# A change to a kernel

A Trainium2 kernel in raw Bass. Each change is traced through the code before it is run; then its result is given, and at the end why.

## The inputs

From the reference program:

~~~python
kernel_name = 'mk_adaln_d1_jaxref_r8_f7d8bc'
~~~

The reference program's inputs, by name, type and shape:

~~~text
L0_attn_x: float32 [16, 512, 128]
L0_attn_Win: float32 [128, 256]
L0_attn_bin_: float32 [256]
L0_attn_Bp: float32 [256, 16]
L0_attn_Cp: float32 [16, 256]
L0_attn_Dp: float32 [256]
L0_attn_Wout: float32 [256, 128]
L0_attn_bout: float32 [128]
L0_ffn_Wr: float32 [128, 8]
L0_ffn_br: float32 [8]
L0_ffn_W1: float32 [8, 128, 512]
L0_ffn_b1: float32 [8, 512]
L0_ffn_g1: float32 [8, 512]
L0_ffn_be1: float32 [8, 512]
L0_ffn_W2: float32 [8, 512, 128]
L0_ffn_b2: float32 [8, 128]
L0_ffn_g2: float32 [8, 128]
L0_ffn_be2: float32 [8, 128]
L0_c: float32 [16, 128]
L0_wmod: float32 [128, 768]
~~~

## The kernel

This version passes the check below. Parts that the changes do not touch are left out, as marked.

~~~python
from contextlib import ExitStack
import concourse.bass as bass
from concourse import mybir
def adaln_ssm_moe_kernel(nc, x_in, win_in, bin_in, bp_in, cp_in, dp_in, wout_in, bout_in, wr_in, br_in,
                         w1_in, b1_in, g1_in, be1_in, w2_in, b2_in, g2_in, be2_in, c_in, wmod_in, out):
    F32, F32R, BF16 = mybir.dt.float32, mybir.dt.float32r, mybir.dt.bfloat16
    I32, U32 = mybir.dt.int32, mybir.dt.uint32
    ALU = mybir.AluOpType
    ACT = mybir.ActivationFunctionType
    AX = mybir.AxisListType.X
    B, L, D = x_in.shape
    P = 128
    J = L // P
    T = B * L
    NT = T // P
    DI, NS = bp_in.shape
    CI = DI // P
    E, _, F = w1_in.shape
    CF = F // P
    TOPK = 2
    EPS = 1e-5
    DECAY = 0.9
    REGION = T + P
    EXPERT_TILES = TOPK * NT + E
    SPARE = E * REGION
    NSPARE = EXPERT_TILES - TOPK * NT
    ROW = D + 2
    NOWHERE = 65536.0
# ... lines 29 to 31 left out
    rows_d = nc.dram_tensor("expert_rows", (SPARE + NSPARE * P, ROW), F32, kind="Internal").ap()
    results_d = nc.dram_tensor("expert_results", (TOPK * T, D), F32, kind="Internal").ap()
    results_v = results_d.rearrange("(n p k) d -> p n (k d)", p=P, k=TOPK)
    gates_d = nc.dram_tensor("gate_b_rows", (1, B * D), F32, kind="Internal").ap()
    with ExitStack() as ctx:
        def sb(name, shape, dt=F32):
            return ctx.enter_context(nc.sbuf_tensor(name, shape, dt))
        def sem(name):
            return ctx.enter_context(nc.semaphore(name))
        bank = [ctx.enter_context(nc.psum_tensor(f"bank{n}", [P, 512], F32)) for n in range(8)]
        X = sb("X", [P, NT, D])
        W1 = sb("W1", [P, E, F])
        W2 = sb("W2", [P, E * CF, D])
        c2 = sb("c2", [P, E, D])
        g2 = sb("g2", [P, E, D])
        be2 = sb("be2", [P, E, D])
        gb_rows = sb("gb_rows", [P, B, D])
        win = sb("win", [P, DI])
# ... lines 50 to 54 left out
        wmod = sb("wmod", [P, 6 * D])
# ... lines 56 to 86 left out
        before = sb("before", [P, P], BF16)
# ... lines 88 to 103 left out
        st = [sb(f"st_{q}", [P, 2 * J, 6]) for q in range(2)]
        mv = [sb(f"mv_{q}", [P, 2 * J, 2]) for q in range(2)]
# ... lines 106 to 128 left out
        ones_e = sb("ones_e", [P, E])
        jump = sb("jump", [P, E])
        it_i = sb("it_i", [P, EXPERT_TILES], I32)
        it_f = sb("it_f", [P, EXPERT_TILES])
        past = sb("past", [P, E, EXPERT_TILES])
        hop = sb("hop", [P, E, EXPERT_TILES])
        tile_e = sb("tile_e", [P, EXPERT_TILES])
        tile_hop = sb("tile_hop", [P, EXPERT_TILES])
        tile_ei = sb("tile_ei", [P, EXPERT_TILES], I32)
        tile_row = sb("tile_row", [P, EXPERT_TILES], I32)
        hrow = [sb(f"hrow_{q}", [P, ROW]) for q in range(2)]
        h3T = [sb(f"h3T_{q}", [P, P]) for q in range(2)]
        r = h1T
        rT = h2T
        stf = [sb(f"stf_{q}", [P, 6]) for q in range(2)]
        mve = [sb(f"mve_{q}", [P, 2, 2]) for q in range(2)]
        sde = [sb(f"sde_{q}", [P, 2]) for q in range(2)]
        rse = [sb(f"rse_{q}", [P, 2]) for q in range(2)]
        v0 = [sb(f"v0_{q}", [P, D]) for q in range(2)]
        v = [sb(f"v_{q}", [P, D]) for q in range(2)]
        sty = [sb(f"sty_{q}", [P, 6]) for q in range(2)]
        vg = [sb(f"vg_{q}", [P, D]) for q in range(2)]
        y = [sb(f"y_{q}", [P, D]) for q in range(2)]
        targets = sb("targets", [P, EXPERT_TILES], I32)
        target = [sb(f"target_{q}", [P, 1], I32) for q in range(2)]
        gate = sb("gate", [P, TOPK, NT])
        SLOTS = 4
        y01 = [W1[:, :, :].rearrange("p e f -> p (e f)")[:, n * J * TOPK * D:(n + 1) * J * TOPK * D].rearrange(
            "p (j k) -> p j k", j=J) for n in range(SLOTS)]
        y0g = n1
        ysum = n2
        ygb = [t[:, :].rearrange("p (j d) -> p j d", j=J) for t in scan]
        XL = B // 2
        x_loaded = [sem(f"x_loaded{n}") for n in range(XL)]
        small_loaded = sem("small_loaded")
        mod_loaded = sem("mod_loaded")
        w1_loaded, w2_loaded, gains_loaded, rows_loaded = (
            sem("w1_loaded"), sem("w2_loaded"), sem("gains_loaded"), sem("rows_loaded"))
        b2_loaded = sem("b2_loaded")
        spare_stored = sem("spare_stored")
        pool_consts = sem("pool_consts")
        dve_setup, act_setup, pe_setup = sem("dve_setup"), sem("act_setup"), sem("pe_setup")
        gb_stored, gb_loaded, b1_stored = sem("gb_stored"), sem("gb_loaded"), sem("b1_stored")
        (n1_ready, t1_done, h1T_ready, xi0_done, xi1_done, xi0_ready, xi1_ready, z_done, u_done, skip_ready,
         scan_ready, mix_ready, mix_done) = [sem(n) for n in (
             "n1_ready", "t1_done", "h1T_ready", "xi0_done", "xi1_done", "xi0_ready", "xi1_ready", "z_done",
             "u_done", "skip_ready", "scan_ready", "mix_ready", "mix_done")]
        (x1_ready, n2_ready, t2_done, h2T_ready, back_done, logit_done, rows_ready, logit_ready, best_ready,
         besti_ready, hot_ready, hots_ready, carry_ready, rank_done, place_ready, placed_ready, slot_ready,
         hotsum_ready, ids_ready) = [sem(n) for n in (
             "x1_ready", "n2_ready", "t2_done", "h2T_ready", "back_done", "logit_done", "rows_ready", "logit_ready",
             "best_ready", "besti_ready", "hot_ready", "hots_ready", "carry_ready", "rank_done", "place_ready",
             "placed_ready", "slot_ready", "hotsum_ready", "ids_ready")]
        stats_ready, mv_ready, ve_ready, guess_ready, nm_ready = [sem(n) for n in (
            "stats_ready", "mv_ready", "ve_ready", "guess_ready", "nm_ready")]
        newton = [[sem(f"{what}{n}_ready") for what in ("sq", "hv", "rs")] for n in range(3)]
        spread_ready = sem("spread_ready")
        bias_done, means_done, c2_ready, w2_ready = sem("bias_done"), sem("means_done"), sem("c2_ready"), sem("w2_ready")
        rows_stored = [sem(f"rows_stored{q}") for q in range(2)]
        count_done, table_step, table_ready, padding_stored = (
            sem("count_done"), sem("table_step"), sem("table_ready"), sem("padding_stored"))
        hrow_loaded = [sem(f"hrow_loaded{q}") for q in range(2)]
        (t3_done, h3T_ready, h_done, r_ready, tr_done, rT_ready, y_done, stf_ready, v0_ready, v_ready, sty_ready,
         vg_ready, y_ready, targets_ready, target_ready) = [sem(n) for n in (
             "t3_done", "h3T_ready", "h_done", "r_ready", "tr_done", "rT_ready", "y_done", "stf_ready", "v0_ready",
             "v_ready", "sty_ready", "vg_ready", "y_ready", "targets_ready", "target_ready")]
        mve_ready, sde_ready, rse_ready = sem("mve_ready"), sem("sde_ready"), sem("rse_ready")
        results_stored = [sem(f"results_stored{q}") for q in range(2)]
        gate_ready = sem("gate_ready")
        y01_loaded = [sem(f"y01_loaded{n}") for n in range(SLOTS)]
        y0g_ready, ysum_ready, ygb_ready, o_ready = (
            sem("y0g_ready"), sem("ysum_ready"), sem("ygb_ready"), sem("o_ready"))
        out_stored = sem("out_stored")
        block = ctx.enter_context(nc.Block())
        HALF = EXPERT_TILES // 2
        PER = 16 * J * TOPK
        def on(i, n):
            return not isinstance(i, int) or 0 <= i < n
# ... lines 207 to 209 left out
        def norms(s):
            return slice(0 if on(s - 1, EXPERT_TILES) else 1, 2 if on(s - 4, EXPERT_TILES) else 1)
        def run(engine, step, first, loop, last):
            for s in range(first, loop[0]):
                step(s, s % 2, s // 2)
            with engine.Fori(loop[0] // 2, loop[1] // 2) as pair:
                step(pair * 2, 0, pair)
                step(pair * 2 + 1, 1, pair)
            for s in range(loop[1], last + 1):
                step(s, s % 2, s // 2)
        def run_tiles(name, engine, step, oldest):
            def one(s):
                return lambda k: engine.value_load(tile_ei[0:1, bass.ds(s + k, 1)], min_val=0, max_val=E - 1)
# ... lines 223 to 232 left out
        def tiles(b):
            return bass.ds(b * J, J)
        @block.sync
        def _(sp):
            sp.dma_start(c_sb[:], c_in).then_inc(mod_loaded, 16)
            sp.dma_start(wmod[:], wmod_in).then_inc(mod_loaded, 16)
            NX = NT // XL
            sp.dma_start(X[:, 0:NX, :], x_v[:, 0:NX, :]).then_inc(x_loaded[0], 16)
# ... lines 241 to 243 left out
            sp.dma_start(cp[:], cp_in).then_inc(small_loaded, 16)
            sp.dma_start(bcol[:], bin_in.rearrange("(c p) -> p c", p=P), allow_slow_non_contiguous=True).then_inc(small_loaded, 16)
            sp.dma_start(dcol[:], dp_in.rearrange("(c p) -> p c", p=P), allow_slow_non_contiguous=True).then_inc(small_loaded, 16)
            sp.dma_start(boutc[:], bout_in.rearrange("(p o) -> p o", o=1), allow_slow_non_contiguous=True).then_inc(small_loaded, 16)
            sp.dma_start(wr[:], wr_in).then_inc(small_loaded, 16)
            sp.dma_start(br[:], br_in.rearrange("(o e) -> o e", o=1).broadcast_to([P, E])).then_inc(small_loaded, 16)
            sp.dma_start(g1r[:], g1_in.rearrange("e (c p) -> (e c) p", p=P)).then_inc(gains_loaded, 16)
            sp.dma_start(be1r[:], be1_in.rearrange("e (c p) -> (e c) p", p=P)).then_inc(gains_loaded, 16)
            sp.dma_start(b1f[:], b1_in).then_inc(gains_loaded, 16)
            sp.dma_start(X[:, NX:2 * NX, :], x_v[:, NX:2 * NX, :]).then_inc(x_loaded[1], 16)
            def on_every_partition(src):
                return src.rearrange("(o e) d -> o e d", o=1).broadcast_to([P, E, D])
            sp.dma_start(c2[:], on_every_partition(b2_in)).then_inc(b2_loaded, 16)
            sp.dma_start(W2[:], w2_in.rearrange("e (c p) d -> p (e c) d", p=P)).then_inc(w2_loaded, 16)
            for n in range(2, XL):
                sp.dma_start(X[:, n * NX:(n + 1) * NX, :], x_v[:, n * NX:(n + 1) * NX, :]).then_inc(x_loaded[n], 16)
            sp.dma_start(g2[:], on_every_partition(g2_in)).then_inc(rows_loaded, 16)
            sp.dma_start(be2[:], on_every_partition(be2_in)).then_inc(rows_loaded, 16)
            sp.dma_start(W1[:], w1_in.rearrange("e p f -> p e f")).then_inc(w1_loaded, 16)
            sp.wait_ge(dve_setup, SETUP_GB)
            sp.dma_start(gates_d.rearrange("o (b d) -> (o b) d", b=B), gb_raw[:]).then_inc(gb_stored, 16)
            sp.wait_ge(gb_stored, 16)
            sp.dma_start(gb_rows[:], gates_d.rearrange("o (b d) -> o b d", b=B).broadcast_to([P, B, D])).then_inc(gb_loaded, 16)
            sp.wait_ge(dve_setup, SETUP_END)
            sp.wait_ge(act_setup, 2)
# ... lines 269 to 280 left out
            for q in range(2):
                sp.wait_ge(rows_stored[q], 16 * J * TOPK * (B // 2))
            def load_rows(i, q, first):
                start = sp.value_load(tile_row[0:1, bass.ds(i, 1)], min_val=0, max_val=SPARE + (NSPARE - 1) * P)
                if not first:
                    sp.wait_ge(t3_done, i - 1)
                    sp.wait_ge(targets_ready, i - 1)
                sp.dma_start(hrow[q][:], rows_d[bass.ds(start, P), :]).then_inc(hrow_loaded[q], 16)
# ... lines 289 to 295 left out
            def load_results(b, n):
                sp.dma_start(y01[n], results_v[:, tiles(b), :]).then_inc(y01_loaded[n], 16)
            def store_out(b):
                sp.wait_ge(o_ready, b + 1)
                sp.dma_start(out_v[:, tiles(b), :], X[:, tiles(b), :]).then_inc(out_stored, 16)
# ... lines 301 to 310 left out
            sp.wait_ge(out_stored, 16 * B)
        @block.gpsimd
        def _(pool):
            nc.gpsimd.iota(offs[:], pattern=[[1, P]], base=0, channel_multiplier=-1).then_inc(pool_consts, 1)
            nc.gpsimd.iota(iota_ei[:], pattern=[[1, E]], base=0, channel_multiplier=0).then_inc(pool_consts, 1)
            nc.gpsimd.iota(token_i[:], pattern=[[TOPK * P, NT]], base=0, channel_multiplier=TOPK).then_inc(pool_consts, 1)
            nc.gpsimd.iota(it_i[:], pattern=[[1, EXPERT_TILES]], base=0, channel_multiplier=0).then_inc(pool_consts, 1)
            nc.gpsimd.memset(decay[:], DECAY).then_inc(pool_consts, 1)
            nc.gpsimd.memset(ones[:], 1.0).then_inc(pool_consts, 1)
            pool.wait_ge(pool_consts, 6)
            def store_rows(b, q):
                pool.wait_ge(rows_ready, b + 1)
                pool.wait_ge(ids_ready, b + 1)
                pool.wait_ge(slot_ready, b + 1)
                pool.nop(nofuse=True)
                for j in range(J):
                    for k in range(TOPK):
                        nc.gpsimd.indirect_dma_start(
                            out=rows_d, out_offset=bass.IndirectOffsetOnAxis(ap=slot[q][:, j, k:k + 1], axis=0),
                            in_=rows[q][:, j, :], in_offset=None).then_inc(rows_stored[q], 16)
            with pool.Fori(0, B - 1, 2) as b:
                for q in range(2):
                    store_rows(b + q, q)
            def store_results(i, q, first):
                pool.wait_ge(targets_ready, i + 1)
                if not first:
                    pool.wait_ge(results_stored[q], (i - q) * 8)
                nc.gpsimd.tensor_copy(target[q][:], targets[:, bass.ds(i, 1)]).then_inc(target_ready, 1)
                pool.wait_ge(target_ready, i + 1)
                pool.wait_ge(y_ready, i + 1)
                pool.nop(nofuse=True)
                nc.gpsimd.indirect_dma_start(
                    out=results_d, out_offset=bass.IndirectOffsetOnAxis(ap=target[q][:], axis=0),
                    in_=y[q][:], in_offset=None, bounds_check=TOPK * T - 1, oob_is_err=False,
                ).then_inc(results_stored[q], 16)
# ... lines 346 to 350 left out
            with pool.Fori(0, B // 2) as pair:
                for q in range(2):
                    b = pair * 2 + q
                    pool.wait_ge(ygb_ready, b + 1)
                    nc.gpsimd.tensor_tensor(X[:, tiles(b), :], ygb[q][:], X[:, tiles(b), :], ALU.add).then_inc(o_ready, 1)
        @block.scalar
        def _(act):
            act.wait_ge(mod_loaded, 32)
            nc.scalar.activation(c_act[:], c_sb[:], ACT.Silu).then_inc(act_setup, 1)
            act.wait_ge(gains_loaded, 48)
            act.wait_ge(dve_setup, SETUP_PADDING)
            nc.scalar.activation(b1hi[:], b1f[:], ACT.Copy).then_inc(act_setup, 1)
            nc.scalar.activation(onesr[:], onesf[:], ACT.Copy).then_inc(act_setup, 1)
            act.wait_ge(dve_setup, SETUP_END)
            def normalise(b, dst, x_tiles, rs_, nm_, ready):
                for j in range(J):
                    ins = nc.scalar.activation(dst[:, j:j + 1, :], X[:, bass.ds(b * J + j, 1), :], ACT.Identity,
                                               bias=nm_[:, x_tiles + j:x_tiles + j + 1],
                                               scale=rs_[:, x_tiles + j:x_tiles + j + 1])
                ins.then_inc(ready, 1)
            def mixer_step(s, q, e):
                if on(s - 2, B):
                    act.wait_ge(nm_ready, s + 2)
                    normalise(s - 2, n2[q], 0, rs[1 - q], nm[1 - q], n2_ready)
                if on(s, B):
# ... lines 376 to 383 left out
                if on(s + 1, B):
                    act.wait_ge(nm_ready, s + 2)
                    normalise(s + 1, n1[1 - q], J, rs[1 - q], nm[1 - q], n1_ready)
                if on(s, B):
# ... lines 388 to 390 left out
                if on(s + 1, B):
# ... lines 392 to 398 left out
                    nc.scalar.activation(spread[1 - q][:], column.rearrange("p (c o) -> p c o", o=1).broadcast_to([P, CF, P]),
                                         ACT.Copy).then_inc(spread_ready, 1)
                if on(s - 2, B):
                    act.wait_ge(back_done, s - 1)
                    if on(s - 4, B):
                        act.wait_ge(rows_stored[q], (s - 2 - q) * (PER // 2))
                    nc.scalar.activation(rows[q][:, :, 0:D], bank[6][:].rearrange("p (j d) -> p j d", j=J),
                                         ACT.Copy).then_inc(rows_ready, 1)
            run(act, mixer_step, FIRST1, LOOP1, LAST1)
            def expert_step(s, q, _):
                if on(s + 1, EXPERT_TILES):
                    act.wait_ge(t3_done, s + 2)
                    nc.scalar.activation(h3T[1 - q][:], bank[0][:, 0:P], ACT.Copy).then_inc(h3T_ready, 1)
                if on(s, EXPERT_TILES):
                    act.wait_ge(h_done, s + 1)
                    nc.scalar.activation(r[q][:], bank[1 + q][:], ACT.Relu).then_inc(r_ready, 1)
                if on(s - 3, EXPERT_TILES):
                    act.wait_ge(v0_ready, s - 2)
                    if on(s - 5, EXPERT_TILES):
                        act.wait_ge(vg_ready, s - 4)
                    nc.scalar.activation(v[1 - q][:], v0[1 - q][:], ACT.Relu).then_inc(v_ready, 1)
                if on(s - 1, EXPERT_TILES):
                    act.wait_ge(tr_done, s)
                    nc.scalar.activation(rT[1 - q][:], bank[3][:], ACT.Copy).then_inc(rT_ready, 1)
                if on(s - 1, EXPERT_TILES) or on(s - 4, EXPERT_TILES):
                    n = norms(s)
                    act.wait_ge(mve_ready, s)
                    nc.scalar.activation(sde[q][:, n], mve[q][:, n, 1], ACT.Sqrt, bias=eps[:]).then_inc(sde_ready, 1)
# ... lines 427 to 430 left out
            def gate_first(b, n, loaded, first):
                q = n % 2
                act.wait_ge(y01_loaded[n], loaded)
                if not first:
                    act.wait_ge(ysum_ready, b - 1)
                for j in range(J):
                    ins = nc.scalar.activation(y0g[q][:, j, :], y01[n][:, j, 0:D], ACT.Copy,
                                               scale=gate[:, 0, bass.ds(b * J + j, 1)])
                ins.then_inc(y0g_ready, 1)
# ... lines 440 to 445 left out
        def _(dve):
            vec = nc.vector
            done = [0]
            def mark(ins):
                ins.then_inc(dve_setup, 1)
                done[0] += 1
# ... lines 452 to 506 left out
            def mixer_step(s, q, e):
                p = 1 - q
                both = slice(0 if on(s - 1, B) else J, 2 * J if on(s + 2, B) else J)
                a, b, c = s - 1, s + 2, s - 3
                any_norm = on(a, B) or on(b, B)
                if on(a, B):
                    dve.wait_ge(z_done, s)
                    vec.tensor_tensor_scan(scan[p][:], decay[:], bank[3][:], 0.0, ALU.mult, ALU.add).then_inc(scan_ready, 1)
                if on(b, B):
                    if isinstance(b, int):
                        for n in range(XL):
                            if b * J * XL // NT == n or (b == LOOP1[0] + 1 and n > 0):
                                dve.wait_ge(x_loaded[n], 16)
                    for j in range(J):
                        ins = vec.bn_stats(st[q][:, J + j, :], X[:, bass.ds(b * J + j, 1), :])
                    if not on(a, B):
                        ins.then_inc(stats_ready, 1)
                if on(c, B):
                    dve.wait_ge(logit_done, c + 1)
                    vec.tensor_tensor(logit[p][:], bank[7][:, 0:J * E].rearrange("p (j e) -> p j e", j=J),
                                      br[:].rearrange("p (o e) -> p o e", o=1).broadcast_to([P, J, E]),
                                      ALU.add).then_inc(logit_ready, 1)
                if on(a, B):
# ... lines 530 to 533 left out
                if on(c, B):
                    dve.wait_ge(logit_ready, c + 1)
                    dve.nop(nofuse=True)
                    for j in range(J):
                        ins = vec.max(best[p][:, j, :], logit[p][:, j, :])
                    ins.then_inc(best_ready, 1)
                if on(c, B):
                    dve.wait_ge(best_ready, c + 1)
                    dve.nop(nofuse=True)
                    for j in range(J):
                        ins = vec.max_index(besti[p][:, j, :], best[p][:, j, :], logit[p][:, j, :])
                    ins.then_inc(besti_ready, 1)
                if on(c, B):
                    dve.wait_ge(besti_ready, c + 1)
                    vec.tensor_tensor(
                        hot[p][:], iota_e[:].rearrange("p (a b e) -> p a b e", a=1, b=1).broadcast_to([P, J, TOPK, E]),
                        besti[p][:, :, 0:TOPK].rearrange("p j (k o) -> p j k o", o=1).broadcast_to([P, J, TOPK, E]),
                        ALU.is_equal).then_inc(hot_ready, 1)
                    vec.tensor_tensor(lead[:, tiles(c)], best[p][:, :, 0], best[p][:, :, 1], ALU.subtract)
# ... lines 553 to 562 left out
                if on(a, B):
                    dve.wait_ge(x1_ready, s)
                    dve.nop(nofuse=True)
                    for j in range(J):
                        ins = vec.bn_stats(st[q][:, j, :], X[:, bass.ds(a * J + j, 1), :])
                    ins.then_inc(stats_ready, 1)
                def square(n):
                    if any_norm:
                        dve.wait_ge(newton[n - 1][2] if n else guess_ready, s + 3)
                        vec.tensor_tensor(sq[q][:, both], rs[q][:, both], rs[q][:, both], ALU.mult).then_inc(newton[n][0], 1)
                def times_v(n):
                    if any_norm:
                        dve.wait_ge(newton[n][0], s + 3)
                        vec.scalar_tensor_tensor(hv[q][:, both], sq[q][:, both], -0.5, ve[q][:, both], ALU.mult,
                                                 ALU.mult).then_inc(newton[n][1], 1)
                def refine(n):
                    if any_norm:
                        dve.wait_ge(newton[n][1], s + 3)
                        vec.scalar_tensor_tensor(rs[q][:, both], hv[q][:, both], 1.5, rs[q][:, both], ALU.add,
                                                 ALU.mult).then_inc(newton[n][2], 1)
                def weights(ch):
# ... lines 584 to 589 left out
                    if on(s, B) and q == 1:
                        if ch == 0:
                            dve.wait_ge(means_done, e + 1)
                        w = W2[:, bass.ds(e * CF + ch, 1), :]
                        ins = vec.scalar_tensor_tensor(
                            w, w, g1T[:, bass.ds(e * CF + ch, 1)], bank[0][:, 0:D].rearrange("p (o d) -> p o d", o=1),
                            ALU.mult, ALU.subtract)
                        if ch == CF - 1:
                            ins.then_inc(w2_ready, 1)
                if any_norm:
                    dve.wait_ge(stats_ready, s + 3)
                    dve.nop(nofuse=True)
                    for j in range(both.start, both.stop):
                        ins = vec.bn_aggr(mv[q][:, j, :], st[q][:, j, :])
                    ins.then_inc(mv_ready, 1)
                if on(c, B):
                    dve.wait_ge(hots_ready, c + 1)
                    vec.tensor_reduce(hotsum[p][:], hots[p][:].rearrange("p j e -> p e j"), axis=AX,
                                      op=ALU.add).then_inc(hotsum_ready, 1)
                if any_norm:
                    dve.wait_ge(mv_ready, s + 3)
                    vec.tensor_scalar(ve[q][:, both], mv[q][:, both, 1], EPS, None, ALU.add).then_inc(ve_ready, 1)
                weights(0)
                if any_norm:
                    dve.wait_ge(ve_ready, s + 3)
                    vec.tensor_scalar(rs[q][:, both].bitcast(I32), ve[q][:, both].bitcast(I32), -0.5, float(0x5F3759DF),
                                      ALU.mult, ALU.add).then_inc(guess_ready, 1)
                weights(1)
                square(0)
# ... lines 619 to 645 left out
                if any_norm:
                    dve.wait_ge(newton[2][2], s + 3)
                    vec.scalar_tensor_tensor(nm[q][:, both], mv[q][:, both, 0], -1.0, rs[q][:, both], ALU.mult,
                                             ALU.mult).then_inc(nm_ready, 1)
            run(dve, mixer_step, FIRST1, LOOP1, LAST1)
            ticks = [0]
            def link(ins):
                ins.then_inc(table_step, 1)
                ticks[0] += 1
                dve.wait_ge(table_step, ticks[0])
            dve.wait_ge(count_done, 1)
            vec.tensor_copy(cnt_i[:], bank[7][:, 0:E])
            link(vec.tensor_scalar(cnt[:], bank[7][:, 0:E], float(P - 1), None, ALU.add))
            link(vec.tensor_copy(nt_i[:], cnt[:]))
            link(vec.tensor_scalar(nt_i[:], nt_i[:], P.bit_length() - 1, None, ALU.logical_shift_right))
            link(vec.tensor_copy(nt_f[:], nt_i[:]))
            vec.tensor_scalar(jump[:], nt_f[:], -float(P), float(REGION), ALU.mult, ALU.add)
            link(vec.tensor_tensor_scan(ends[:], ones_e[:], nt_f[:], 0.0, ALU.mult, ALU.add))
            for e in range(E):
                vec.tensor_scalar(past[:, e, :], it_f[:], ends[:, e:e + 1], None, ALU.is_ge)
                ins = vec.tensor_scalar(hop[:, e, :], it_f[:], ends[:, e:e + 1], jump[:, e:e + 1], ALU.is_ge, ALU.mult)
            link(ins)
            vec.tensor_reduce(tile_e[:], past[:].rearrange("p e i -> p i e"), axis=AX, op=ALU.add)
            link(vec.tensor_reduce(tile_hop[:], hop[:].rearrange("p e i -> p i e"), axis=AX, op=ALU.add))
            vec.tensor_scalar(tile_ei[:], tile_e[:], float(E - 1), None, ALU.min)
            vec.scalar_tensor_tensor(tile_row[:], it_f[:], float(P), tile_hop[:], ALU.mult, ALU.add).then_inc(table_ready, 1)
            dve.wait_ge(table_ready, 1)
            dve.wait_ge(rows_loaded, 32)
            def wide(ap):
                return ap.rearrange("p (o d) -> p o d", o=1)
            def target_of(i, q):
                dve.wait_ge(hrow_loaded[q], (i + 2 - q) * 8)
                vec.scalar_tensor_tensor(targets[:, bass.ds(i, 1)], hrow[q][:, D + 1:D + 2], tile_e[:, bass.ds(i, 1)],
                                         hrow[q][:, D:D + 1], ALU.not_equal, ALU.add).then_inc(targets_ready, 1)
            def expert_step(s, q, expert):
                p = 1 - q
                if on(s - 2, EXPERT_TILES) or on(s - 5, EXPERT_TILES):
                    n = norms(s - 1)
                    dve.wait_ge(sde_ready, s - 1)
                    vec.reciprocal(rse[p][:, n], sde[p][:, n]).then_inc(rse_ready, 1)
                if on(s - 5, EXPERT_TILES):
                    e = expert(-5)
                    vec.scalar_tensor_tensor(wide(vg[p][:]), wide(v[p][:]), mve[p][:, 1, 0:1], g2[:, bass.ds(e, 1), :],
                                             ALU.subtract, ALU.mult).then_inc(vg_ready, 1)
                if on(s - 3, EXPERT_TILES):
                    e3 = expert(-3)
                    dve.wait_ge(y_done, s - 2)
                    dve.wait_ge(rse_ready, s - 2)
                    vec.scalar_tensor_tensor(wide(v0[p][:]), wide(bank[4 + p][:, 0:D]), rse[q][:, 0:1],
                                             c2[:, bass.ds(e3, 1), :], ALU.mult, ALU.add).then_inc(v0_ready, 1)
                if on(s - 1, EXPERT_TILES):
                    dve.wait_ge(r_ready, s)
                    dve.nop(nofuse=True)
                    vec.bn_stats(stf[p][:], r[p][:]).then_inc(stf_ready, 1)
                if on(s - 4, EXPERT_TILES):
                    dve.wait_ge(v_ready, s - 3)
                    dve.nop(nofuse=True)
                    vec.bn_stats(sty[q][:], v[q][:]).then_inc(sty_ready, 1)
                if on(s - 5, EXPERT_TILES):
                    dve.wait_ge(vg_ready, s - 4)
                    dve.wait_ge(rse_ready, s - 1)
                    if on(s - 7, EXPERT_TILES):
                        dve.wait_ge(results_stored[p], (s - 5 - p) * 8)
                    vec.scalar_tensor_tensor(wide(y[p][:]), wide(vg[p][:]), rse[p][:, 1:2], be2[:, bass.ds(e, 1), :],
                                             ALU.mult, ALU.add).then_inc(y_ready, 1)
                if on(s + 1, EXPERT_TILES):
                    target_of(s + 1, p)
                if on(s - 1, EXPERT_TILES):
                    dve.wait_ge(stf_ready, s)
                    dve.nop(nofuse=True)
                    ins = vec.bn_aggr(mve[q][:, 0, :], stf[p][:])
                if on(s - 4, EXPERT_TILES):
                    dve.wait_ge(sty_ready, s - 3)
                    dve.nop(nofuse=True)
                    ins = vec.bn_aggr(mve[q][:, 1, :], sty[q][:])
                if on(s - 1, EXPERT_TILES) or on(s - 4, EXPERT_TILES):
                    ins.then_inc(mve_ready, 1)
# ... lines 723 to 725 left out
            def sums(b, n, first):
                q = n % 2
                dve.wait_ge(y0g_ready, b + 1)
                for j in range(J):
                    ins = vec.scalar_tensor_tensor(ysum[q][:, j, :], y01[n][:, j, D:2 * D], gate[:, 1, bass.ds(b * J + j, 1)],
                                                   y0g[q][:, j, :], ALU.mult, ALU.add)
                ins.then_inc(ysum_ready, 1)
                dve.wait_ge(ysum_ready, b + 1)
                if not first:
                    dve.wait_ge(o_ready, b - 1)
                vec.tensor_tensor(ygb[q][:], ysum[q][:], gb_rows[:, bass.ds(b, 1), :].broadcast_to([P, J, D]),
                                  ALU.mult).then_inc(ygb_ready, 1)
# ... lines 738 to 743 left out
        def _(pe):
# ... lines 745 to 749 left out
            for n in range(5):
                mm(bank[1][:, n * B:(n + 1) * B], wmod[:, n * D:(n + 1) * D], cT[:], start=True, stop=True)
            mm(bank[2][0:B, 0:D], cT[:], wmod[:, 5 * D:6 * D], start=True, stop=True).then_inc(pe_setup, 1)
            pe.wait_ge(small_loaded, 16 * 9)
            for ch in range(CI):
                ins = tr(bank[3][:, ch * NS:(ch + 1) * NS], cp[:, ch * P:(ch + 1) * P], ident[0:NS, 0:NS])
            ins.then_inc(pe_setup, 1)
            pe.wait_ge(gains_loaded, 48)
            tr(bank[4][:, 0:E * CF], g1r[:], ident[0:E * CF, 0:E * CF])
            tr(bank[4][:, E * CF:2 * E * CF], be1r[:], ident[0:E * CF, 0:E * CF]).then_inc(pe_setup, 1)
            pe.wait_ge(dve_setup, SETUP_END)
            def transpose_batch(to, of):
                for j in range(J):
                    ins = tr(bank[to][:, j * P:(j + 1) * P], of(j), ident[:])
                return ins
            def mixer_step(s, q, e):
                p = 1 - q
                if on(s, B):
                    pe.wait_ge(h1T_ready, s + 1)
                    mm(bank[1][:], win[:, 0:P], h1T[q][:], start=True, stop=True).then_inc(xi0_done, 1)
                    mm(bank[2][:], win[:, P:2 * P], h1T[q][:], start=True, stop=True).then_inc(xi1_done, 1)
                    if isinstance(s, int) and s == 0:
                        pe.wait_ge(w2_loaded, 16)
                    pe.wait_ge(spread_ready, s + 1)
                    for ch in range(CF):
# ... lines 775 to 786 left out
                if on(s - 3, B):
# ... lines 788 to 795 left out
                    mm(acc, ones[:], carry[:].rearrange("p (o e) -> p o e", o=1).broadcast_to([P, J, E]),
                       start=False, stop=True).then_inc(rank_done, 1)
                if on(s, B):
                    pe.wait_ge(xi0_ready, s + 1)
                    mm(bank[3][:], wz[:, 0, :], xi[q][:, 0, :], start=True, stop=False)
                    pe.wait_ge(xi1_ready, s + 1)
                    mm(bank[3][:], wz[:, 1, :], xi[q][:, 1, :], start=False, stop=True).then_inc(z_done, 1)
                    mm(bank[4][:], wu[:, 0, :], xi[q][:, 0, :], start=True, stop=False)
                    mm(bank[4][:], wu[:, 1, :], xi[q][:, 1, :], start=False, stop=True).then_inc(u_done, 1)
                if on(s + 1, B):
                    pe.wait_ge(n1_ready, s + 2)
# ... lines 807 to 809 left out
                if on(s - 2, B):
# ... lines 811 to 813 left out
                    for j in range(J):
                        ins = mm(bank[7][:, j * E:(j + 1) * E], h2T[q][:, j * P:(j + 1) * P], wr[:], start=True, stop=True)
                    ins.then_inc(logit_done, 1)
                    transpose_batch(6, lambda j: h2T[q][:, j * P:(j + 1) * P]).then_inc(back_done, 1)
            run(pe, mixer_step, FIRST1, LOOP1, LAST1)
            pe.wait_ge(carry_ready, B)
            pe.wait_ge(place_ready, B)
            mm(bank[7][:, 0:E], ones[:], carry[:], start=True, stop=True).then_inc(count_done, 1)
            pe.wait_ge(w1_loaded, 16)
            pe.wait_ge(b1_stored, 32)
            pe.wait_ge(table_ready, 1)
            def expert_step(s, q, expert):
                p = 1 - q
                if on(s + 1, EXPERT_TILES):
                    pe.wait_ge(hrow_loaded[p], (s + 3 - p) * 8)
                    if on(s, EXPERT_TILES):
                        pe.wait_ge(h3T_ready, s + 1)
                    tr(bank[0][:, 0:P], hrow[p][:, 0:D], ident[:]).then_inc(t3_done, 1)
                if on(s, EXPERT_TILES):
                    e = expert(0)
                    h = bank[1 + q][:].rearrange("p (o f) -> p o f", o=1)
                    pe.wait_ge(h3T_ready, s + 1)
                    if on(s - 2, EXPERT_TILES):
                        pe.wait_ge(r_ready, s - 1)
                    mm(h, onesr[:], b1_parts[:, bass.ds(e, 1), :], start=True, stop=False)
                    mm(h, h3T[q][:], W1[:, bass.ds(e, 1), :], start=False, stop=True).then_inc(h_done, 1)
                if on(s - 1, EXPERT_TILES):
                    pe.wait_ge(r_ready, s)
                    if on(s - 2, EXPERT_TILES):
                        pe.wait_ge(rT_ready, s - 1)
                    for ch in range(CF):
                        ins = tr(bank[3][:, ch * P:(ch + 1) * P], r[p][:, ch * P:(ch + 1) * P], ident[:])
                    ins.then_inc(tr_done, 1)
                if on(s - 2, EXPERT_TILES):
                    e2 = expert(-2)
                    acc = bank[4 + q][:, 0:D].rearrange("p (o d) -> p o d", o=1)
                    pe.wait_ge(rT_ready, s - 1)
                    if on(s - 4, EXPERT_TILES):
                        pe.wait_ge(v0_ready, s - 3)
                    for ch in range(CF):
                        ins = mm(acc, rT[q][:, ch * P:(ch + 1) * P], W2[:, bass.ds(e2 * CF + ch, 1), :],
                                 start=(ch == 0), stop=(ch == CF - 1))
                    ins.then_inc(y_done, 1)
            run_tiles(mybir.EngineType.PE, pe, expert_step, -2)
SETUP_PADDING, SETUP_CT, SETUP_GB, SETUP_END = 2, 3, 7, 12
_INS = ['L0_attn_x', 'L0_attn_Win', 'L0_attn_bin_', 'L0_attn_Bp', 'L0_attn_Cp', 'L0_attn_Dp', 'L0_attn_Wout',
        'L0_attn_bout', 'L0_ffn_Wr', 'L0_ffn_br', 'L0_ffn_W1', 'L0_ffn_b1', 'L0_ffn_g1', 'L0_ffn_be1', 'L0_ffn_W2',
        'L0_ffn_b2', 'L0_ffn_g2', 'L0_ffn_be2', 'L0_c', 'L0_wmod']
def kernel(**inputs):
# ... lines 863 to 867 left out
    for name in _INS:
        a = _np.ascontiguousarray(inputs[name])
        arrays[f"in_{name}"] = a
        args.append(nc.dram_tensor(f"in_{name}", a.shape, mybir.dt.from_np(a.dtype), kind="ExternalInput").ap())
    shape = tuple(inputs['L0_attn_x'].shape)
    args.append(nc.dram_tensor("out_x", shape, mybir.dt.float32, kind="ExternalOutput").ap())
# ... lines 874 to 877 left out
~~~

## The check

Each version is built for the chip and then run in the instruction-level simulator with its race detector on. The run must end, and the outputs must be finite and agree with the reference within bounds. A version can fail by a data race, a semaphore race, a deadlock, NaN or inf, wrong values, a read of memory that it has not written, or a refusal by the build. The simulator fills memory that was never written with NaN and refuses most reads of bytes that still belong to an earlier tile. The race detector takes semaphore waits and drains, with what follows from them, as order. Queue order serves between TensorE's matmuls and transposes, except in the row-tile case below; on another engine it does not order a compute instruction's write after an earlier compute instruction's read, whatever the distance. It also counts as data races, when nothing orders them, two engines on one PSUM bank and 32-partition quadrant, reads included; two matmuls from different row tiles of one tiling mode into one bank and quadrant; and two Pool instructions in which different Q7 cores both read or both write the same 16 partitions, the cores being counted from each operand's start partition. A wait on an engine's compute instruction covers its earlier compute instructions. Most reads of SBUF or PSUM bytes last written under another tensor's name are refused, padding included.

## Change 1, to the kernel above

~~~diff
--- before.py
+++ after.py
@@ -40,7 +40,8 @@
             return ctx.enter_context(nc.semaphore(name))
         bank = [ctx.enter_context(nc.psum_tensor(f"bank{n}", [P, 512], F32)) for n in range(8)]
         X = sb("X", [P, NT, D])
-        W1 = sb("W1", [P, E, F])
+        W1hi = sb("W1hi", [P, E, F], F32R)
+        W1lo = sb("W1lo", [P, E, F], F32R)
         W2 = sb("W2", [P, E * CF, D])
         c2 = sb("c2", [P, E, D])
         g2 = sb("g2", [P, E, D])
@@ -132,19 +133,23 @@
         it_f = sb("it_f", [P, EXPERT_TILES])
         past = sb("past", [P, E, EXPERT_TILES])
         hop = sb("hop", [P, E, EXPERT_TILES])
+        W1E = 2
+        w1_raw = [t[:].rearrange("p e i -> p (e i)")[:, 0:W1E * F].rearrange("p (e f) -> p e f", e=W1E)
+                  for t in (past, hop)]
         tile_e = sb("tile_e", [P, EXPERT_TILES])
         tile_hop = sb("tile_hop", [P, EXPERT_TILES])
         tile_ei = sb("tile_ei", [P, EXPERT_TILES], I32)
         tile_row = sb("tile_row", [P, EXPERT_TILES], I32)
         hrow = [sb(f"hrow_{q}", [P, ROW]) for q in range(2)]
-        h3T = [sb(f"h3T_{q}", [P, P]) for q in range(2)]
+        h3hi = [sb(f"h3hi_{q}", [P, P], F32R) for q in range(2)]
+        h3lo = [sb(f"h3lo_{q}", [P, P], F32R) for q in range(2)]
         r = h1T
         rT = h2T
         stf = [sb(f"stf_{q}", [P, 6]) for q in range(2)]
         mve = [sb(f"mve_{q}", [P, 2, 2]) for q in range(2)]
         sde = [sb(f"sde_{q}", [P, 2]) for q in range(2)]
         rse = [sb(f"rse_{q}", [P, 2]) for q in range(2)]
-        v0 = [sb(f"v0_{q}", [P, D]) for q in range(2)]
+        v0 = [wmod[:, n * D:(n + 1) * D] for n in range(2)]
         v = [sb(f"v_{q}", [P, D]) for q in range(2)]
         sty = [sb(f"sty_{q}", [P, 6]) for q in range(2)]
         vg = [sb(f"vg_{q}", [P, D]) for q in range(2)]
@@ -153,7 +158,7 @@
         target = [sb(f"target_{q}", [P, 1], I32) for q in range(2)]
         gate = sb("gate", [P, TOPK, NT])
         SLOTS = 4
-        y01 = [W1[:, :, :].rearrange("p e f -> p (e f)")[:, n * J * TOPK * D:(n + 1) * J * TOPK * D].rearrange(
+        y01 = [W2[:, :, :].rearrange("p e d -> p (e d)")[:, n * J * TOPK * D:(n + 1) * J * TOPK * D].rearrange(
             "p (j k) -> p j k", j=J) for n in range(SLOTS)]
         y0g = n1
         ysum = n2
@@ -162,9 +167,11 @@
         x_loaded = [sem(f"x_loaded{n}") for n in range(XL)]
         small_loaded = sem("small_loaded")
         mod_loaded = sem("mod_loaded")
-        w1_loaded, w2_loaded, gains_loaded, rows_loaded = (
-            sem("w1_loaded"), sem("w2_loaded"), sem("gains_loaded"), sem("rows_loaded"))
+        w1_loaded = [sem(f"w1_loaded{q}") for q in range(2)]
+        w2_loaded, gains_loaded, rows_loaded = (
+            sem("w2_loaded"), sem("gains_loaded"), sem("rows_loaded"))
         b2_loaded = sem("b2_loaded")
+        w1hi_ready, w1lo_ready = sem("w1hi_ready"), sem("w1lo_ready")
         spare_stored = sem("spare_stored")
         pool_consts = sem("pool_consts")
         dve_setup, act_setup, pe_setup = sem("dve_setup"), sem("act_setup"), sem("pe_setup")
@@ -179,18 +186,18 @@
              "x1_ready", "n2_ready", "t2_done", "h2T_ready", "back_done", "logit_done", "rows_ready", "logit_ready",
              "best_ready", "besti_ready", "hot_ready", "hots_ready", "carry_ready", "rank_done", "place_ready",
              "placed_ready", "slot_ready", "hotsum_ready", "ids_ready")]
-        stats_ready, mv_ready, ve_ready, guess_ready, nm_ready = [sem(n) for n in (
-            "stats_ready", "mv_ready", "ve_ready", "guess_ready", "nm_ready")]
+        mv_ready, ve_ready, guess_ready, nm_ready = [sem(n) for n in ("mv_ready", "ve_ready", "guess_ready", "nm_ready")]
         newton = [[sem(f"{what}{n}_ready") for what in ("sq", "hv", "rs")] for n in range(3)]
+        stats_ready, first_stats_ready = sem("stats_ready"), sem("first_stats_ready")
         spread_ready = sem("spread_ready")
         bias_done, means_done, c2_ready, w2_ready = sem("bias_done"), sem("means_done"), sem("c2_ready"), sem("w2_ready")
         rows_stored = [sem(f"rows_stored{q}") for q in range(2)]
         count_done, table_step, table_ready, padding_stored = (
             sem("count_done"), sem("table_step"), sem("table_ready"), sem("padding_stored"))
         hrow_loaded = [sem(f"hrow_loaded{q}") for q in range(2)]
-        (t3_done, h3T_ready, h_done, r_ready, tr_done, rT_ready, y_done, stf_ready, v0_ready, v_ready, sty_ready,
+        (t3_done, h3hi_ready, h3lo_ready, h_done, r_ready, tr_done, rT_ready, y_done, stf_ready, v0_ready, v_ready, sty_ready,
          vg_ready, y_ready, targets_ready, target_ready) = [sem(n) for n in (
-             "t3_done", "h3T_ready", "h_done", "r_ready", "tr_done", "rT_ready", "y_done", "stf_ready", "v0_ready",
+             "t3_done", "h3hi_ready", "h3lo_ready", "h_done", "r_ready", "tr_done", "rT_ready", "y_done", "stf_ready", "v0_ready",
              "v_ready", "sty_ready", "vg_ready", "y_ready", "targets_ready", "target_ready")]
         mve_ready, sde_ready, rse_ready = sem("mve_ready"), sem("sde_ready"), sem("rse_ready")
         results_stored = [sem(f"results_stored{q}") for q in range(2)]
@@ -259,7 +266,10 @@
                 sp.dma_start(X[:, n * NX:(n + 1) * NX, :], x_v[:, n * NX:(n + 1) * NX, :]).then_inc(x_loaded[n], 16)
             sp.dma_start(g2[:], on_every_partition(g2_in)).then_inc(rows_loaded, 16)
             sp.dma_start(be2[:], on_every_partition(be2_in)).then_inc(rows_loaded, 16)
-            sp.dma_start(W1[:], w1_in.rearrange("e p f -> p e f")).then_inc(w1_loaded, 16)
+            for n in range(E // W1E):
+                if n >= 2:
+                    sp.wait_ge(w1lo_ready, n - 1)
+                sp.dma_start(w1_raw[n % 2], w1_in[n * W1E:(n + 1) * W1E].rearrange("e p f -> p e f")).then_inc(w1_loaded[n % 2], 16)
             sp.wait_ge(dve_setup, SETUP_GB)
             sp.dma_start(gates_d.rearrange("o (b d) -> (o b) d", b=B), gb_raw[:]).then_inc(gb_stored, 16)
             sp.wait_ge(gb_stored, 16)
@@ -318,6 +328,12 @@
             nc.gpsimd.memset(decay[:], DECAY).then_inc(pool_consts, 1)
             nc.gpsimd.memset(ones[:], 1.0).then_inc(pool_consts, 1)
             pool.wait_ge(pool_consts, 6)
+            for n in range(E // W1E):
+                part = slice(n * W1E, (n + 1) * W1E)
+                pool.wait_ge(w1_loaded[n % 2], n // 2 * 16 + 16)
+                nc.gpsimd.tensor_copy(W1hi[:, part, :], w1_raw[n % 2]).then_inc(w1hi_ready, 1)
+                pool.wait_ge(w1hi_ready, n + 1)
+                nc.gpsimd.tensor_tensor(W1lo[:, part, :], w1_raw[n % 2], W1hi[:, part, :], ALU.subtract).then_inc(w1lo_ready, 1)
             def store_rows(b, q):
                 pool.wait_ge(rows_ready, b + 1)
                 pool.wait_ge(ids_ready, b + 1)
@@ -408,7 +424,7 @@
             def expert_step(s, q, _):
                 if on(s + 1, EXPERT_TILES):
                     act.wait_ge(t3_done, s + 2)
-                    nc.scalar.activation(h3T[1 - q][:], bank[0][:, 0:P], ACT.Copy).then_inc(h3T_ready, 1)
+                    nc.scalar.activation(h3hi[1 - q][:], bank[0][:, 0:P], ACT.Copy).then_inc(h3hi_ready, 1)
                 if on(s, EXPERT_TILES):
                     act.wait_ge(h_done, s + 1)
                     nc.scalar.activation(r[q][:], bank[1 + q][:], ACT.Relu).then_inc(r_ready, 1)
@@ -416,7 +432,7 @@
                     act.wait_ge(v0_ready, s - 2)
                     if on(s - 5, EXPERT_TILES):
                         act.wait_ge(vg_ready, s - 4)
-                    nc.scalar.activation(v[1 - q][:], v0[1 - q][:], ACT.Relu).then_inc(v_ready, 1)
+                    nc.scalar.activation(v[1 - q][:], v0[1 - q], ACT.Relu).then_inc(v_ready, 1)
                 if on(s - 1, EXPERT_TILES):
                     act.wait_ge(tr_done, s)
                     nc.scalar.activation(rT[1 - q][:], bank[3][:], ACT.Copy).then_inc(rT_ready, 1)
@@ -519,8 +535,7 @@
                                 dve.wait_ge(x_loaded[n], 16)
                     for j in range(J):
                         ins = vec.bn_stats(st[q][:, J + j, :], X[:, bass.ds(b * J + j, 1), :])
-                    if not on(a, B):
-                        ins.then_inc(stats_ready, 1)
+                    ins.then_inc(first_stats_ready, 1)
                 if on(c, B):
                     dve.wait_ge(logit_done, c + 1)
                     vec.tensor_tensor(logit[p][:], bank[7][:, 0:J * E].rearrange("p (j e) -> p j e", j=J),
@@ -537,6 +552,13 @@
                     for j in range(J):
                         ins = vec.max(best[p][:, j, :], logit[p][:, j, :])
                     ins.then_inc(best_ready, 1)
+                if on(b, B):
+                    dve.wait_ge(first_stats_ready, b + 1)
+                    dve.nop(nofuse=True)
+                    for j in range(J, 2 * J):
+                        ins = vec.bn_aggr(mv[q][:, j, :], st[q][:, j, :])
+                    if not on(a, B):
+                        ins.then_inc(mv_ready, 1)
                 if on(c, B):
                     dve.wait_ge(best_ready, c + 1)
                     dve.nop(nofuse=True)
@@ -596,10 +618,10 @@
                             ALU.mult, ALU.subtract)
                         if ch == CF - 1:
                             ins.then_inc(w2_ready, 1)
-                if any_norm:
-                    dve.wait_ge(stats_ready, s + 3)
+                if on(a, B):
+                    dve.wait_ge(stats_ready, s)
                     dve.nop(nofuse=True)
-                    for j in range(both.start, both.stop):
+                    for j in range(J):
                         ins = vec.bn_aggr(mv[q][:, j, :], st[q][:, j, :])
                     ins.then_inc(mv_ready, 1)
                 if on(c, B):
@@ -691,7 +713,7 @@
                     e3 = expert(-3)
                     dve.wait_ge(y_done, s - 2)
                     dve.wait_ge(rse_ready, s - 2)
-                    vec.scalar_tensor_tensor(wide(v0[p][:]), wide(bank[4 + p][:, 0:D]), rse[q][:, 0:1],
+                    vec.scalar_tensor_tensor(wide(v0[p]), wide(bank[4 + p][:, 0:D]), rse[q][:, 0:1],
                                              c2[:, bass.ds(e3, 1), :], ALU.mult, ALU.add).then_inc(v0_ready, 1)
                 if on(s - 1, EXPERT_TILES):
                     dve.wait_ge(r_ready, s)
@@ -710,6 +732,9 @@
                                              ALU.mult, ALU.add).then_inc(y_ready, 1)
                 if on(s + 1, EXPERT_TILES):
                     target_of(s + 1, p)
+                if on(s + 1, EXPERT_TILES):
+                    dve.wait_ge(h3hi_ready, s + 2)
+                    vec.tensor_tensor(h3lo[p][:], bank[0][:, 0:P], h3hi[p][:], ALU.subtract).then_inc(h3lo_ready, 1)
                 if on(s - 1, EXPERT_TILES):
                     dve.wait_ge(stf_ready, s)
                     dve.nop(nofuse=True)
@@ -819,7 +844,7 @@
             pe.wait_ge(carry_ready, B)
             pe.wait_ge(place_ready, B)
             mm(bank[7][:, 0:E], ones[:], carry[:], start=True, stop=True).then_inc(count_done, 1)
-            pe.wait_ge(w1_loaded, 16)
+            pe.wait_ge(w1lo_ready, E // W1E)
             pe.wait_ge(b1_stored, 32)
             pe.wait_ge(table_ready, 1)
             def expert_step(s, q, expert):
@@ -827,16 +852,18 @@
                 if on(s + 1, EXPERT_TILES):
                     pe.wait_ge(hrow_loaded[p], (s + 3 - p) * 8)
                     if on(s, EXPERT_TILES):
-                        pe.wait_ge(h3T_ready, s + 1)
+                        pe.wait_ge(h3lo_ready, s + 1)
                     tr(bank[0][:, 0:P], hrow[p][:, 0:D], ident[:]).then_inc(t3_done, 1)
                 if on(s, EXPERT_TILES):
                     e = expert(0)
                     h = bank[1 + q][:].rearrange("p (o f) -> p o f", o=1)
-                    pe.wait_ge(h3T_ready, s + 1)
+                    pe.wait_ge(h3lo_ready, s + 1)
                     if on(s - 2, EXPERT_TILES):
                         pe.wait_ge(r_ready, s - 1)
                     mm(h, onesr[:], b1_parts[:, bass.ds(e, 1), :], start=True, stop=False)
-                    mm(h, h3T[q][:], W1[:, bass.ds(e, 1), :], start=False, stop=True).then_inc(h_done, 1)
+                    mm(h, h3hi[q][:], W1hi[:, bass.ds(e, 1), :], start=False, stop=False)
+                    mm(h, h3hi[q][:], W1lo[:, bass.ds(e, 1), :], start=False, stop=False)
+                    mm(h, h3lo[q][:], W1hi[:, bass.ds(e, 1), :], start=False, stop=True).then_inc(h_done, 1)
                 if on(s - 1, EXPERT_TILES):
                     pe.wait_ge(r_ready, s)
                     if on(s - 2, EXPERT_TILES):
~~~

### Trace

1. The hunks in order.
- `W1` becomes `W1hi` and `W1lo`, both F32R, shape [P,E,F].
- `w1_raw[0]` and `w1_raw[1]` are views of `past` and `hop`, `W1E*F` elements each. `h3T` becomes `h3hi` and `h3lo`, F32R.
- `v0` becomes two column slices of `wmod`. `y01` moves from `W1` to `W2`.
- New semaphores: `w1_loaded[0..1]`, `w1hi_ready`, `w1lo_ready`, `first_stats_ready`, `h3hi_ready`, `h3lo_ready`.
- SP loads W1 in `E // W1E` chunks. Pool splits each into hi and lo.
- ACT writes `h3hi` and reads `v0` as a slice.
- DVE mixer: `bn_aggr` split in two, `stats_ready` recounted.
- DVE expert: new `h3lo` subtraction from `bank[0]`.
- PE waits on `w1lo_ready` and `h3lo_ready`, with three matmuls for one.

2. Shapes. The transpose of `hrow[p][:, 0:D]` into `bank[0][:, 0:P]` gives D=128. `bank[6]` viewed as J×D gives J=4, and `bank[1+q]` viewed as one row of F gives F=512, CF=4. `e = s // 2` with `on(s, B) and q == 1` suggests B=2E. Four `y01` slots take 4·1024=4096 elements, so E≥8. With E=8, B=16: NT=64, EXPERT_TILES=136, `past` holds 1088 elements, `w1_raw` needs 1024. `W2` holds 8·4·128=4096. Both views fit. Growth is 16 KiB for `W1lo`, plus 2 KiB less 1 KiB for `h3`, minus 1 KiB for `v0`. The total cannot be formed, because many allocations are left out.

3. SP and Pool handshake, n=0..3.
- n=0,1: SP loads with no wait. Pool waits `w1_loaded[0]>=16`, then `w1_loaded[1]>=16`.
- n=2: SP waits `w1lo_ready>=1`, the subtraction of chunk 0, last reader of `w1_raw[0]`. Pool waits `w1_loaded[0]>=32`.
- n=3: SP waits `w1lo_ready>=2`. Pool waits `w1_loaded[1]>=32`.
Can two DMAs share a semaphore in flight? Load 2 follows `w1lo_ready>=1`, which follows the wait for 16 on the same semaphore, so no. Pool needs only the loads, and SP needs only Pool, so no cycle forms. `pool.wait_ge(w1hi_ready, n + 1)` orders the read of `W1hi`. All operands start at partition 0, so each core keeps its own partitions. The DMA is fp32 to fp32, no cast.

4. Reuse of `past` and `hop`. Pool's last reads are n=2 (`past`) and n=3 (`hop`). DVE later writes `vec.tensor_scalar(past[:, e, :], ...)` and `hop[:, e, :]`. Is that write ordered after `w1lo_ready` 3 and 4? DVE first waits `count_done>=1`. On PE the `count_done` matmul stands before `pe.wait_ge(w1lo_ready, E // W1E)`, so that wait gives DVE nothing. Another chain is needed.

5. The chain through `rows_stored`. Pool issues `store_rows` DMAs after the W1 loop. ACT waits `rows_stored[q] >= (s - 2 - q) * (PER // 2)` once s≥4, then raises `rows_ready`; later ACT work reaches PE and DVE, and `count_done` follows the whole mixer. So DVE's table writes come after some Pool-issued DMA completed. What did Pool wait on before issuing it? In the W1 loop it waits `w1hi_ready>=4` last. That covers the copy of n=3 and, by the check's rule, earlier Pool instructions, including the subtraction of n=2. So `past` is closed. The subtraction of n=3, reading `hop`, comes after that wait. Pool never waits on `w1lo_ready`. The printed `store_rows` waits are `rows_ready`, `ids_ready`, `slot_ready`, all raised by other engines, then a `nop`, which is not a drain. A DMA issued later on the Pool queue is issue order, not completion of the earlier compute instruction; the Trainium skill, "GPSIMD Engine Reference", says completion gates only what waits on that instruction's semaphore.

6. Other waiters on `w1lo_ready`. SP waits for at most 2. PE waits for 4, but after `count_done`, and the next PE increment, `t3_done`, sits behind `pe.wait_ge(table_ready, 1)`, which DVE raises after writing `hop`. The next wait on a Pool compute instruction is `target_ready`, in the expert phase. The diff lists every use of the new semaphore. So DVE's write of `hop` elements 0..1023 has no order after Pool's read of `w1_raw[1]` at n=3: a write after read between engines, present on every schedule however far apart in time.

7. Mixer recount. `first_stats_ready` rises once per b=s+2, and the wait is `b + 1`: s=-2 waits 1, s=13 waits 16. `stats_ready` now rises only when `on(a, B)`: s=1 gives 1 and waits 1, s=16 gives 16 and waits 16. `mv_ready` rises once per step from s=-2: by the first block for s=-2..0, by the second from s=1; the wait `s + 3` is 1 at s=-2, 4 at s=1. At s≥1 the increment sits on the later `bn_aggr` and covers the earlier. The earlier write of `mv[q][:, J:]` at step s follows the `nm` read at s-2; DVE waits on its own later instructions in step s-1, such as `mv_ready`, which cover it. These counts hold.

8. `bank[0]` in the expert phase. PE transposes tile s+1 (`t3_done`=s+2), ACT copies after that wait, DVE reads after `h3hi_ready>=s+2`, so ACT and DVE never overlap on the bank. PE's next transpose, at step s+1, waits `h3lo_ready>=s+2`. ACT's write of `h3hi[p]` follows `t3_done`, a PE instruction later than the matmuls of tile s-1 that read it; `h3lo[p]` inherits this through `h3hi_ready`. DVE takes one PSUM input only. Cycle test: DVE at step s needs PE's first instruction of step s, which needs `h3lo` from DVE step s-1 and `hrow_loaded`, which SP issues after `targets_ready` from earlier DVE steps. The graph runs forward. The loop bounds in `run_tiles` are left out.

9. `v0` in `wmod` and `y01` in `W2`. The last `wmod` readers are setup matmuls ending in `pe_setup`, long before `y_done`, which DVE waits on before writing `v0`. Names match, since both are views. The waits before `load_results` are left out; the loads need `results_stored`, which follows `y_ready` and so `y_done`, the last `W2` reader.

10. Precision and legality. hi·hi + hi·lo + lo·hi drops only the lo·lo term. The accumulation has one `start=True`, first, and pairs F32R with F32R. On Pool writing F32R or reading it beside fp32, the Trainium skill does not say.

11. Weighing. The unordered pair in step 6, Pool's read of `hop` as `w1_raw[1]` against DVE's table write, is the one fault the printed lines show, met right after the mixer phase. A build refusal for space or F32R on Pool would come earlier but is not shown. The forecast is a data race.

Verdict before the run: it fails with a data race (chance of passing: 36 in 100).

### Result

The version failed with a data race.

~~~text
RaceCondition: Single-core race (core 0)
WRITE(hop) without proper synchronization with prior op READ(hop) which is Pool instruction #19, but this WRITE is only synchronized with Pool instructions through #18.
Prior Instruction I-462 :  PL TensorTensor wait:S[w1hi_ready]>=4 out=[dt.float32r@W1lo_set+3072:[[4096, 128], [1, 1024]]] in=[dt.float32@hop_set:[[1088, 128], [1, 1024]], dt.float32r@W1hi_set+3072:[[4096, 128], [1, 1024]]] op=AluOpType.subtract  update:S[w1lo_ready]++1
Current Instruction I-2696 : DVE TensorScalarPtr out=[dt.float32@hop_set:[[1088, 128], [1, 136]]] in=[dt.float32@it_f_set:[[136, 128], [1, 136]], dt.float32@ends_set:[[8, 128], [1, 1]], dt.float32@jump_set:[[8, 128], [1, 1]]] op0=AluOpType.is_ge reverse0=False op1=AluOpType.mult reverse1=False apply_transpose=False is_tensor_scalar_addr=False is_scalar_tensor_tensor=False is_tensor_tensor_scan=False negate_second_output=False 
~~~

## Trying a fix

Step 6 found this fault: Pool #19 (I-462, `w1hi_ready`>=4) is chunk 3's subtraction reading `hop`, and DVE I-2696 writes `hop` knowing Pool only through #18. DVE must wait for all `w1lo_ready` increments before the table writes.

~~~diff
--- before.py
+++ after.py
@@ -677,4 +677,5 @@
                 dve.wait_ge(table_step, ticks[0])
             dve.wait_ge(count_done, 1)
+            dve.wait_ge(w1lo_ready, E // W1E)
             vec.tensor_copy(cnt_i[:], bank[7][:, 0:E])
             link(vec.tensor_scalar(cnt[:], bank[7][:, 0:E], float(P - 1), None, ALU.add))
~~~

The fourth `w1lo_ready` increment comes from the subtraction that reads `hop`, so the wait orders both table arrays after Pool. It cannot deadlock: the Pool loop needs only the loads and its own counts, and nothing increments the semaphore after 4. No space is added. What remains is a second fault hidden behind the first, most likely in the `W2` or `wmod` reuse or the float32r operands; the traced orders for these hold. Chance of passing: 85 in 100.

The patched version passed the check.

The run confirms that the wait closes the race and that the check finds no second fault behind it; the patched version was not run on a chip. It cures the fault. "DVE must wait" is too narrow: PE's `w1lo_ready` wait placed before the `count_done` matmul would also order the writes. The wait also holds DVE instructions that touch neither array; directly before the `for e in range(E)` table loop it would hold fewer. The whole change is kept.

## Why change 1 failed

A write on one engine must be ordered after the other engine's earlier read of the same bytes, by a wait that covers the read's completion, directly or through a chain. The Trainium skill, "GPSIMD Engine Reference", says a Pool instruction's completion gates only waiters on its semaphore. The mixer steps and the `store_rows` DMAs lie between the accesses, so actual corruption is unlikely (not run). Before the change, the printed code had no Pool access to `hop`.

The trace in hindsight. Steps 4 to 6 decided it, and they hold: `count_done` precedes PE's `w1lo_ready` wait, and Pool's own wait stops at the copy of n=3.

Step 2 inferred B=2E from a loop index and E≥8 from the `y01` slots; the message's 1088, 136 and 4096 agree with E=8, B=16. Steps 5, 8 and 9 rested partly on left-out lines: the mixer chain to `count_done`, the `run_tiles` bounds, the waits before `load_results`. The build accepted the SBUF growth and F32R operands on Pool, which settles the doubts of steps 2 and 10 for the builder. The patched version differs from the failing one only by the added wait, so the rest of the change passed in the simulator with it.

To carry over. When a change borrows a later-used buffer as staging, check that the later writer is ordered after the last staging read, directly or through a chain. A wait on that read's semaphore at its final count does this; by the check's rule a wait on a later compute instruction of the same engine, or on a drain of it, does too. A wait placed after the increment that the writer relies on gives it nothing.
